# A change to a kernel

A Trainium2 kernel in raw Bass. Each change is traced through the code before it is run; then its result is given, and at the end why.

## The inputs

The reference program's inputs, by name, type and shape:

~~~text
x: float32 [2048, 128]
adj: float32 [2048, 2048]
L0_gnn_W_proj: float32 [128, 128]
L0_gnn_b_proj: float32 [128]
L0_gnn_W_gcn: float32 [128, 128]
L0_gnn_b_gcn: float32 [128]
L0_ffn_Wg: float32 [128, 8]
L0_ffn_bg: float32 [8]
L0_ffn_bias: float32 [8]
L0_ffn_W1: float32 [8, 128, 256]
L0_ffn_b1: float32 [8, 256]
L0_ffn_W2: float32 [8, 256, 128]
L0_ffn_b2: float32 [8, 128]
L1_gnn_w: float32 [128, 128]
L1_ffn_ln1_w: float32 [128]
L1_ffn_ln2_w: float32 [128]
L1_ffn_wq: float32 [128, 128]
L1_ffn_wk: float32 [64, 128]
L1_ffn_wv: float32 [64, 128]
L1_ffn_wo: float32 [128, 128]
L1_ffn_router_w: float32 [8, 128]
L1_ffn_w1: float32 [8, 341, 128]
L1_ffn_w2: float32 [8, 128, 341]
L1_ffn_w3: float32 [8, 341, 128]
~~~

## The kernel

This version passes the check below. Parts that the changes do not touch are left out, as marked.

~~~python
from contextlib import ExitStack
import concourse.bass as bass
from concourse import mybir
F32 = mybir.dt.float32
F16 = mybir.dt.float16
BF16 = mybir.dt.bfloat16
I32 = mybir.dt.int32
ALU = mybir.AluOpType
ACT = mybir.ActivationFunctionType
AX_X = mybir.AxisListType.X
P = 128
T = 2048
D = 128
NT = T // P
CW = 512
NC = T // CW
# ... lines 17 to 29 left out
GROUPS = len(GTS)
EARLY = GTS[0] + GTS[1]
FIRST = (2 * EARLY * P - E1 * (P - 1) + P - 1) // P
SLOTS = (2 * T + E1 * (P - 1)) // P
IDS = ((0, FIRST), (FIRST, SLOTS))
OPEN_END = 2 * EARLY + E1
BLOCKS = E1 * NT
EMPTY_ROWS = 8
RW = D + 2
W13 = 4 * H1
WSPLIT = W13 + 2 * 3 * D
NH = 4
NKV = 2
# ... lines 43 to 47 left out
class Chain:
# ... lines 49 to 60 left out
    def turn_ends(self, per):
        assert self.here == per, (self.here, per)
# ... lines 63 to 66 left out
def program(nc, x_in, adj_t, adj_in, w_proj, b_proj, w_gcn, b_gcn, f0_wg, f0_bg, f0_bias, f0_w1, f0_b1,
            f0_w2, f0_b2, g1_w, ln1, ln2, wq, wk, wv, wo, w_router, f1_w1, f1_w2, f1_w3, cos_t, sin_t, out):
    with ExitStack() as ctx:
# ... lines 70 to 73 left out
        A = sb("A", [P, NT, T])
# ... lines 75 to 77 left out
        R = sb("R", [P, 5 * T])
        xT = sb("xT", [P, T])
# ... lines 80 to 107 left out
        fbuf = R[:, 0:FB * T].rearrange("p (b t) -> p b t", b=FB)
        mbuf = R[:, FB * T:(FB + 1) * T].bitcast(BF16).rearrange("p (b t) -> p b t", b=2)
        h2T = R[:, 4 * T:5 * T]
        ROW_TILES = (xn[:, :, :].rearrange("p t d -> p (t d)"), xT[:, :], h2T)
        EARLY_ROWS = 13
        def row_buffer(i):
            return i % 3 if i < EARLY_ROWS else 2
        def row_tile(i):
            return ROW_TILES[row_buffer(i)]
        a_row, f_row, e_row, c_row = (R[:, n * T:(n + 1) * T] for n in range(4))
# ... lines 118 to 121 left out
        st_w1 = R[:, 0:512].rearrange("p (s h) -> p s h", s=2)
        st_w2 = R[:, 512:1024].rearrange("p (s k d) -> p s k d", s=2, k=K0)
        w1h = R[:, 1024:1280].bitcast(F16).rearrange("p (s h) -> p s h", s=2)
        w1l = R[:, 1280:1536].bitcast(F16).rearrange("p (s h) -> p s h", s=2)
        w2h = R[:, 1536:1792].bitcast(F16).rearrange("p (s k d) -> p s k d", s=2, k=K0)
        w2l = R[:, 1792:2048].bitcast(F16).rearrange("p (s k d) -> p s k d", s=2, k=K0)
        h32 = R[:, 2048:2048 + 4 * CW].rearrange("p (b t) -> p b t", b=4)
        o = 2048 + 4 * CW
        hh_hi = R[:, o:o + 4 * K0 * CW // 2].bitcast(F16).rearrange("p (b k t) -> p b k t", b=4, k=K0)
        o += 2 * K0 * CW
        hh_lo = R[:, o:o + 4 * K0 * CW // 2].bitcast(F16).rearrange("p (b k t) -> p b k t", b=4, k=K0)
# ... lines 133 to 135 left out
        xh, xl = G16[:, 0:T], G16[:, T:2 * T]
        assert o <= 5 * T
        hagg = R[:, 0:2 * CW].rearrange("p (b t) -> p b t", b=2)
        zs = R[:, 2 * CW:4 * CW].rearrange("p (b t) -> p b t", b=2)
        ez = R[:, 4 * CW:6 * CW].rearrange("p (b t) -> p b t", b=2)
        frow = R[:, 6 * CW:8 * CW].rearrange("p (b t) -> p b t", b=2)
        cos_sb = R[:, 2 * T:3 * T]
        sin_sb = R[:, 3 * T:4 * T]
        o = 4 * T
        wq32, wk32, wv32, wo32, wr32 = (R[:, o + a:o + b] for a, b in ((0, 128), (128, 192), (192, 256), (256, 384), (384, 392)))
        o += 392
        watt = R[:, o:o + 456].bitcast(F16).rearrange("p (s n) -> p s n", s=2)
        WQ, WQR, WK, WKR, WV, WR = 0, 128, 256, 320, 384, 448
        o += 456
        A16 = A[:, :, :].bitcast(F16)
        KQ = 3 * HD
        def slot(c, j, n=1):
            return A[:, j:j + n, CW * c:CW * c + CW]
        def half(c, j, k):
            return A16[:, j, 2 * CW * c + CW * k:2 * CW * c + CW * k + CW]
        def queries(c, h):
            return half(c, h // 2, h % 2)
        def keys(c, kv):
            return half(c, 2, kv)
        def values(t, kv):
            o = CW * (t // TPC) + NKV * HD * (t % TPC) + HD * kv
            return A[:, 3, o:o + HD]
        def q16(c, part):
            return half(c, 4, part)
        def k16(c, part):
            return half(c, 5, part)[0:NKV * HD]
        rope = slot(0, 6, 6)
        yT = A[:, 0, :].rearrange("p (c t) -> p c t", c=NC)
        o_sb = [A[:, 1, CW * c:CW * c + CW] for c in range(NC)]
        d_sb = [A[:, j, CW * c:CW * c + CW] for c, j in ((1, 14), (1, 15), (0, 14), (3, 15))]
        squares = A[:, 14, 0:CW].rearrange("p (t d) -> p t d", t=TPC)
        Pb = slot(3, 6, 8).rearrange("p (b h) t -> p b h t", b=2)
        THREE_FROM = 3 * TPC
        def probabilities(n, pair):
            b = n % 2 if n < THREE_FROM else n % 3
            if b == 2:
                return A[:, 4 + pair, 0:2 * CW].rearrange("p (h t) -> p h t", h=2)
            return Pb[:, b, 2 * pair:2 * pair + 2, :]
        def head_sums(c, pair):
            flat = G[:, :, :].rearrange("p t d -> p (t d)")
            return flat[:, 2 * CW * pair:2 * CW * (pair + 1)].rearrange("p (h t) -> p h t", h=2)
        o = 0
        pm = A[:, 15, o:o + NH * TPC * NC].rearrange("p (h q b) -> p h q b", h=NH, q=TPC)
        o += NH * TPC * NC
        m32 = A[:, 15, o:o + 16].rearrange("p (h q) -> p h q", h=NH)
        o = 4 * T + 848
        ident_b = R[:, o:o + 64].bitcast(BF16)
        ident_h = R[:, o + 64:o + 128].bitcast(F16)
        mask_ts = R[:, o + 128:o + 192].bitcast(BF16)
        mask_st = R[:, o + 192:o + 256].bitcast(BF16)
        neg_rows = R[0:NH * TPC, o + 256:o + 256 + 64 * NC].bitcast(F16).rearrange("p (c t) -> p c t", c=NC)
# ... lines 192 to 199 stand in the diff
        second_rows = R[:, NT * RW:2 * NT * RW].rearrange("p (t w) -> p t w", w=RW)
        ROWS_AT = 2 * NT * RW + 10 * NT * 8
# ... lines 202 to 210 stand in the diff
        assert ENDS[5] == FIRST and ENDS[-1] == SLOTS
        batch_of = [b for b, count in enumerate(BATCHES) for _ in range(count)]
        def slot_rows(n):
            return homes[n]
        def loaded_target(n):
            return slot_rows(n)[:, D + 1:D + 2].bitcast(I32)
        def loaded_targets(n, count):
            first = 0
            for size, home in HOMES:
                if first <= n < first + size:
                    assert n + count <= first + size
                    rows = home[:, RW * (n - first):RW * (n - first + count)].rearrange("p (s w) -> p s w", w=RW)
                    return rows[:, :, D + 1].bitcast(I32)
                first += size
        silu_sb = [A[:, 6 + n, 3 * CW:3 * CW + 3 * P] for n in range(2)]
        g32 = [A[:, 8 + n, 3 * CW:3 * CW + 3 * P] for n in range(2)]
        g16 = [A16[:, 10 + n // 2, 6 * CW + CW * (n % 2):6 * CW + CW * (n % 2) + 3 * P] for n in range(6)]
        g16 += [A16[:, 13, 7 * CW:7 * CW + 3 * P], g_last[:, :]]
        x16 = [A16[:, 13, 6 * CW + P * n:6 * CW + P * n + P] for n in range(4)]
# ... lines 230 to 236 stand in the diff
        def group_cols(g):
            o, v = 0, []
            for n in (TE[g], 2 * TE[g], TE[g] // 2, 2 * GTS[g], 2 * GTS[g]):
                v.append(free_cols(1 + g, o, n))
                o += n
            return v
        pos, hot_pos, many, pos_f, pos_i = zip(*(group_cols(g) for g in range(GROUPS)))
        many, pos_i = [v.bitcast(F16) for v in many], [v.bitcast(I32) for v in pos_i]
        taken = [free_cols(1, 128 + 8 * n, E1) for n in range(GROUPS)]
        table = lambda c, o, n: free_cols(c, o, n)[0:1]
        count, fulls, blocks, fresh, rise, ends_gap = (table(3, 128 + 8 * n, E1) for n in range(6))
        region_ends, region_steps, fresh_end = table(3, 176, 3 * E1), table(3, 200, 3 * E1), table(3, 224, E1)
        ids_of = lambda v: [v[:, a:b] for a, b in IDS]
        block_f, block_i = ids_of(table(0, 0, SLOTS)), ids_of(table(0, 40, SLOTS).bitcast(I32))
        o = 4 * T + 848 + 512
        lower_h, ones_h = R[:, o:o + 64].bitcast(F16), R[:, o + 64:o + 128].bitcast(F16)
        upto = R[:, o + 128:o + 192].rearrange("p (a b) -> p a b", b=E1)
        slot_no = R[0:1, o + 192:o + 192 + SLOTS]
        filled, touched = R[0:1, o + 256:o + 256 + EARLY], R[0:1, o + 272:o + 272 + NT]
        expert_no, region = R[:, o + 288:o + 296], R[:, o + 296:o + 304]
        scratch = A[0:1, 14, 2 * CW + H1 + 1:2 * CW + H1 + 1 + (SLOTS - FIRST) * 3 * E1]
        empty_rows = xn[:, :, :].rearrange("p t d -> p (t d)")[:, 0:EMPTY_ROWS * RW].rearrange("p (b w) -> p b w", w=RW)
        spare, target = R[:, o + 304:o + 304 + SLOTS].bitcast(I32), R[:, o + 344:o + 344 + SLOTS].bitcast(I32)
        assert o + 384 <= 5 * T
        xT16 = xT[:, :].bitcast(F16)
        xT16 = xT[:, :].bitcast(F16)
        lg1 = R[:, 2 * NT * RW:2 * NT * RW + 10 * NT * 8].rearrange("p (n t e) -> p n t e", n=10, e=8)
        th, tl = xT16[:, 0:T], xT16[:, T:2 * T]
        slots_in = nc.dram_tensor("slots_in", ((BLOCKS + 1) * P, RW), F32, kind="Internal").ap()
        slots_out = nc.dram_tensor("slots_out", (2 * T + SLOTS * P, D), F32, kind="Internal").ap()
        w_split = nc.dram_tensor("w_split", (E1 + 1, P, WSPLIT), F16, kind="Internal").ap()
        ps = ctx.enter_context(nc.psum_tensor("ps", [P, 8, CW], F32))
        s_x = [sem(f"x_chunk{g}_loaded") for g in range(NC)]
        s_first = sem("first_operands_loaded")
        s_small = sem("small_loaded")
        s_A = [sem(f"adj_tile_{j}_loaded") for j in range(NT)]
        s_const = sem("constants_made")
        s_cpool = sem("pool_steps")
        s_dve = sem("vector_steps")
        s_acts = sem("scalar_steps")
        s_var = sem("variance_ready")
        s_rstd = sem("rstd_ready")
        s_xn = sem("rows_normalised")
        s_xna = sem("rows_normalised_by_scalar")
# ... lines 281 to 298 left out
        s_row = [sem(f"adj_rows_in_buffer_{b}_loaded") for b in range(3)]
# ... lines 300 to 346 left out
        s_qr = sem("query_rotated")
        s_kr = sem("key_rotated")
        s_qhi = sem("query_high_ready")
        s_khi = sem("key_high_ready")
        s_V = sem("values_ready")
        s_qlo = sem("query_low_ready")
        s_klo = sem("key_low_ready")
        s_mc = sem("masks_made")
        s_stack = [sem(f"queries_keys_stacked_chunk{i}") for i in range(NC)]
        s_rm = sem("row_max_bank_filled")
        s_rmf = sem("row_max_bank_read")
        s_m = sem("row_max_ready")
        s_negT = sem("row_max_transposed")
        s_nrow = [sem(f"row_max_pair{j}_stacked") for j in range(NH // 2)]
        s_zero = sem("head_sums_cleared")
        s_den = sem("denominators_ready")
        s_sum = sem("probabilities_summed")
        s_st = sem("scores_ready")
        s_p = sem("probabilities_ready")
        s_pv = sem("probabilities_used")
        s_od = sem("attention_sums_copied")
        s_x4 = sem("attention_added")
        s_ms = sem("mean_square_ready")
        s_r2 = sem("rms_ready")
        s_fn = sem("router_rows_ready")
        s_tr1 = sem("layer1_rows_transposed")
        s_thi = sem("layer1_high_ready")
        s_tlo = sem("layer1_low_ready")
        s_route = sem("router_steps")
        s_re = sem("router_exp_ready")
        s_whi = sem("expert1_weights_high")
        s_wlo = sem("expert1_weights_low")
        s_h1 = sem("gate_unit_product")
        s_h3 = sem("up_unit_product")
        s_silu = sem("silu_ready")
        s_hh = sem("hidden1_ready")
        s_ghi = sem("hidden1_high")
        s_glo = sem("hidden1_low")
        s_y1 = sem("expert1_output")
        s_made = sem("slot_constants_made")
        s_sT = sem("slot_rows_transposed")
        s_sxh = sem("slot_rows_high")
        s_sxl = sem("slot_rows_low")
        s_yc = sem("slot_output_copied")
        s_fn2 = sem("second_rows_ready")
# ... lines 392 to 399 stand in the diff
        s_in = [sem(f"rows_scattered_{w}") for w in ("early", "late")]
        s_scat = [sem(f"outputs_scattered_{w}") for w in ("early", "late")]
        s_pairs = [s_x[2], s_row[2], s_x[0]]
        pairs_base = [AGAIN, 16 * sum(row_buffer(i) == 2 for i in range(NT)), AGAIN + 16 * (E1 // 2)]
        s_wst, s_pair = s_x[0:2], [None, *s_ld0, s_x[3], s_attw]
        steps = [(c, j) for c in range(NC) for j in [*range(TPC * c + TPC - 1, TPC * c - 1, -1), *range(TPC * c)]]
        def first_step(c, j):
            return j == TPC * c + TPC - 1
        def last_step(c, j):
            return j == (TPC * c - 1 if c else 0)
        def max_units(c):
            return [("max", t, h, b) for t in range(TPC * c, TPC * c + TPC) for h in range(NH) for b in range(c + 1)]
        def neg_units(c):
            return [("neg", c)]
        def filled_by_pe(what):
            return what[0] in ("max", "neg", "out", "tr", "logit", "rank", "w", "t", "qa", "qb", "ka", "kb", "v", "dt", "db")
        before = {(0, 0): [("w", 3)],
                  (0, 1): [("v", 2), ("qa", 2), ("qb", 2), ("qsum", 2)],
                  (0, 2): [("qlow", 2), ("ka", 2), ("kb", 2), ("ksum", 2)],
                  (0, 3): [("klow", 2)],
                  (1, 0): [("qa", 3), ("qb", 3), ("qsum", 3)],
                  (1, 1): [("qlow", 3), ("ka", 3), ("kb", 3), ("ksum", 3)],
                  (1, 2): [("klow", 3), ("v", 3)]}
        behind = {(0, 0): [("elu", 3), ("t", 2)], (0, 1): [("stat", 3)], (0, 2): [("rows1", 3)], (0, 3): [("t", 3)]}
        chain_units = {(1, 1): [("dt", 0)], (1, 2): [("db", 0)], (1, 3): [("out", 0), ("stats", 0)],
                       (1, 7): [("rows", 0)], (2, 1): [("tr", 0)], (2, 2): [("rows2", 0)], (2, 3): [("logit", 0)],
                       (2, 7): [("dt", 1)], (2, 8): [("db", 1)], (2, 11): [("choose", 0)],
                       (3, 0): [("dt", 2), ("out", 1), ("db", 2), ("exp", 0)],
                       (3, 1): [("out", 2), ("stats", 1), ("stats", 2), ("weigh", 0)],
                       (3, 2): [("rows", 1), ("rows", 2), ("rank", 0)], (3, 4): [("tr", 1), ("tr", 2)],
                       (3, 5): [("logit", 1), ("logit", 2), ("choose", 1), ("rows2", 1), ("rows2", 2)],
                       (3, 6): [("exp", 1), ("weigh", 1)], (3, 7): [("rank", 1)]}
        units_at = {}
        unit_no = {}
        unit_bank, bank_prev, unit_chunk, last_in = {}, {}, {}, {}
        def number(what, c, bank):
            unit_no[what] = len(unit_no)
            unit_bank[what], bank_prev[what], unit_chunk[what] = bank, last_in.get(bank), c
            last_in[bank] = unit_no[what]
        BANKS = (4, 5, 7)
        for what in max_units(0) + neg_units(0):
            number(what, 0, BANKS[len(unit_no) % 2])
        before_sums = []
        for c in range(NC):
            own = [step for step in steps if step[0] == c]
            todo = max_units(c + 1) if c + 1 < NC else []
            late = 1 if c == 1 else 0
            per_step = -(-len(todo) // (len(own) - 1 - late))
            for turn, step in enumerate(own):
                units = todo[(turn - late) * per_step:(turn + 1 - late) * per_step] if turn >= late else []
# ... lines 450 to 453 left out
                for what in units:
                    if filled_by_pe(what):
                        number(what, c, BANKS[len(unit_no) % 3] if c < NC - 1 else 4 + len(unit_no) % 2)
            before_sums.append(last_in[7])
        TAIL_BANK = 7
        last_of_steps = len(unit_no)
        for what in (("dt", NC - 1), ("db", NC - 1), ("out", NC - 1), ("tr", NC - 1), ("logit", NC - 1), ("rank", 2)):
# ... lines 461 to 464 left out
        for c in range(NC):
            mine = [n for n, step in enumerate(steps) if step[0] == c]
            pool_steps += mine[:-DIRECT[c]] if c < NC - 1 else []
        sum_no = {n: 2 * k for k, n in enumerate(pool_steps)}
        buffer_of = [n % 2 if n < THREE_FROM else n % 3 for n in range(len(steps))]
        last_user = {n: max(m for m in range(n) if buffer_of[m] == buffer_of[n]) for n in range(len(steps))
                     if buffer_of[n] in buffer_of[:n]}
        summed = [sum(2 for n in pool_steps if steps[n][0] <= c) for c in range(NC)]
# ... lines 473 to 480 left out
        inverse_rows = A[:, 14, 0:CW]
# ... lines 482 to 486 left out
        PACE = 2 * (len(steps) - len([c for c, _ in steps if c == NC - 1]) + 11)
# ... lines 488 to 518 left out
        def _(sp):
# ... lines 520 to 522 left out
            def load_rows(i):
# ... lines 524 to 531 left out
                sp.dma_start(row_tile(i), adj_in[i]).then_inc(s_row[row_buffer(i)], 16)
            ROWS_BEHIND = {3: (0,), 4: (1,), 6: (2,), 7: (3,), 9: (4,), 10: (5,), 12: (6,), 13: (7,), 15: (8, 9, 10, 11, 12, 13)}
            for j in range(NT):
                sp.dma_start(A[:, j, :], adj_t[j]).then_inc(s_A[j], 16)
# ... lines 536 to 560 left out
            sp.dma_start(slots_in[0:BLOCKS * P, :].rearrange("(k p b) w -> p k (b w)", p=P, b=EMPTY_ROWS),
                         empty_rows.rearrange("p b w -> p (b w)").unsqueeze(1).broadcast_to([P, whole_tiles, EMPTY_ROWS * RW])
# ... lines 563 to 565 left out
            for dst, src in ((cos_sb, cos_t), (sin_sb, sin_t)):
                for j in range(2):
                    sp.dma_start(dst[2 * HD * j:2 * HD * (j + 1), :], src.unsqueeze(1).broadcast_to([HD, 2, T])).then_inc(s_attw, 16)
# ... lines 569 to 577 left out
            def stack(c, of_queries):
                done, src, first, pairs, order = ((s_qlo, q16, 0, NH // 2, (0, 1, 0)) if of_queries else
                                                  (s_klo, k16, 2, NKV // 2, (0, 0, 1)))
                sp.wait_ge(done, c + 1)
                for n, part in enumerate(order):
                    for j in range(pairs):
                        sp.dma_start(A16[HD * n:HD * n + HD, first + j, 2 * CW * c:2 * CW * c + 2 * CW],
                                     src(c, part)[2 * HD * j:2 * HD * (j + 1)]).then_inc(s_stack[c], 16)
            def stack_row_max(c):
                sp.wait_ge(s_negT, c + 1)
                for j in range(NH // 2):
                    row = A16[KQ:KQ + 1, j, 2 * CW * c:2 * CW * c + 2 * CW]
# ... lines 590 to 610 left out
            stack(3, False)
            store_split(3)
            store_split(4)
            stack_row_max(2)
            stack_row_max(3)
            for e in (5, 6, 7):
                store_split(e)
            sp.dma_start(w_split[E1], split1[:, (E1 - 1) % 2]).then_inc(s_wst[(E1 - 1) % 2], 16)
            place = {}
            def read_blocks(b):
                g = 0 if ENDS[b] <= FIRST else 1
                o = ENDS[b] - BATCHES[b]
                i = o - IDS[g][0]
                if i == 0:
                    sp.wait_ge(s_route, BLOCKS_KNOWN[g])
                _, places = nc.values_load_multi_w_load_instructions(block_i[g][0:1, i:i + BATCHES[b]], (mybir.EngineType.SP,),
                                                                     min_val=0, max_val=BLOCKS, skip_runtime_bounds_check_because=CLAMPED)
                for n, v in zip(range(o, ENDS[b]), places):
                    place[n] = v
            def load_weights(n):
                if n >= WB:
                    sp.wait_ge(s_y1, n - WB + 1)
                sp.dma_start(w1s[n % WB], w_split[bass.ds(place[n] // NT, 1), :, :].rearrange("a p w -> (a p) w")
                             ).then_inc(s_w1l[n % WB], 16)
            blocks_in = slots_in.rearrange("(b p) w -> b p w", p=P)
            def load_slot_rows(b):
                g = 0 if ENDS[b] <= FIRST else 1
                o = ENDS[b] - BATCHES[b]
                if b >= XB:
                    sp.wait_ge(s_sT, ENDS[b - XB])
                if o == IDS[g][0]:
                    sp.wait_ge(s_in[g], 16 * 2 * (EARLY, NT - EARLY)[g])
                for n in range(o, ENDS[b]):
                    sp.dma_start(slot_rows(n), blocks_in[bass.ds(place[n], 1), :, :].rearrange("a p w -> (a p) w")
                                 ).then_inc(s_xr[b % XB], 16)
            def load_pairs(c):
                src = slots_out[2 * P * TPC * c:2 * P * TPC * (c + 1), :]
                sp.dma_start(pair_rows(c).rearrange("p (t w) -> p t w", t=TPC),
                             src.rearrange("(t p n) d -> p t (n d)", t=TPC, n=2)).then_inc(s_pairs[c], 16)
            def load_pairs_of_tile(q):
                t = TPC * (NC - 1) + q
                sp.dma_start(pair_rows(NC - 1)[:, 2 * D * q:2 * D * q + 2 * D],
                             slots_out[2 * P * t:2 * P * (t + 1), :].rearrange("(p n) d -> p (n d)", n=2)).then_inc(s_pair[1 + q], 16)
            for b in range(4):
# ... lines 655 to 676 stand in the diff
            sp.wait_ge(s_scat[1], 16 * (SLOTS - OPEN_END))
            for q in range(TPC):
                load_pairs_of_tile(q)
            for q in range(0, TPC, 2):
                sp.wait_ge(s_fin, NC + q)
                sp.dma_start(out[:, TPC * (NC - 1) + q, :], x[:, TPC * (NC - 1) + q, :]).then_inc(s_out, 16)
            sp.wait_ge(s_out, 16 * (NC - 1 + TPC))
        @block.gpsimd
        def _(pool):
            chain = Chain(pool, s_cpool)
            pool.memset(neg_half[:, :], -0.5)
            pool.memset(ones[:, :], 1.0)
            for n, v in enumerate((SW, 1.0, SH)):
                pool.memset(factor[:, n:n + 1], v)
            pool.memset(ones_b[:, :], 1.0)
            chain(pool.memset(ident[:, :], 0.0))
            pool.affine_select(out=ident[:, :], in_=ident[:, :], compare_op=ALU.not_equal, fill=1.0, base=0,
                               pattern=[[-1, P]], channel_multiplier=1).then_inc(s_const, 1)
            pool.iota(rev[:, :, :], pattern=[[0, NT], [-1, 8]], base=8, channel_multiplier=0,
                      allow_small_or_imprecise_dtypes=True).then_inc(s_const, 1)
            def inverse_root(n, g):
                pool.wait_ge(s_var, n)
                pool.tensor_tensor(rstd[:, TPC * g:TPC * g + TPC], ve[:, TPC * g:TPC * g + TPC],
                                   neg_half[:, 0:TPC], ALU.pow).then_inc(s_rstd, 1)
            for g in range(NC):
                inverse_root(g + 1, g)
            for g in range(ON_SCALAR):
                w = slice(TPC * g, TPC * g + TPC)
                pool.wait_ge(s_var, NC + g + 1)
                chain(pool.tensor_tensor(rstd[:, w], ve[:, w], neg_half[:, 0:TPC], ALU.pow))
                chain(pool.tensor_scalar(dis[:, w], rstd[:, w], -1.0, None, ALU.mult))
                pool.tensor_tensor(rd[:, w], mv[:, w, 0], dis[:, w], ALU.mult).then_inc(s_rstd, 1)
            for g in range(ON_SCALAR, NC):
                inverse_root(NC + g + 1, g)
            def times(out, v, n):
                f = factor[:, n:n + 1]
                if len(v.shape) == 3:
                    f = f.unsqueeze(2)
                return pool.tensor_tensor(out, v, f.broadcast_to(list(v.shape)), ALU.mult)
            def split_expert0(s, count, free):
                pool.wait_ge(s_ld0[s], 48 * count)
                times(st_w1[:, s], st_w1[:, s], 0)
                chain(times(flat0(st_w2, s), flat0(st_w2, s), 0))
                if free is not None:
# ... lines 721 to 730 left out
            pool.iota(empty_rows[:, :, D + 1].bitcast(I32), pattern=[[0, EMPTY_ROWS]], base=2 * T + SLOTS * P,
# ... lines 732 to 767 left out
            pool.iota(slot_no, pattern=[[1, SLOTS]], base=0, **whole)
            pool.iota(spare, pattern=[[P, SLOTS]], base=2 * T, channel_multiplier=1).then_inc(s_made, 1)
            def rows_root(g):
# ... lines 771 to 775 left out
                for kv in range(NKV):
# ... lines 777 to 791 left out
            def add_to_sums(n):
                c, j = steps[n]
# ... lines 794 to 817 left out
            for n in pool_steps:
                c, turn = steps[n][0], n - 2 * steps[n][0] * (steps[n][0] + 1)
# ... lines 820 to 836 left out
            def scatter_rows(g, t, which):
                late = int(g == GROUPS - 1)
                pool.indirect_dma_start(out=slots_in[:, :],
                                        out_offset=bass.IndirectOffsetOnAxis(ap=pos_i[g][:, GTS[g] * which + t:GTS[g] * which + t + 1], axis=0),
                                        in_=row_of(which, TILES[g].start + t), in_offset=None, bounds_check=BLOCKS * P - 1).then_inc(s_in[late], 16)
# ... lines 842 to 844 left out
            def scatter_output(n):
                g = 0 if n < OPEN_END else 1
                pool.wait_ge(s_yc, n + 1)
                pool.indirect_dma_start(out=slots_out[:, :],
                                        out_offset=bass.IndirectOffsetOnAxis(ap=loaded_target(n) if n < FIRST else target[:, n:n + 1], axis=0),
                                        in_=slot_out(n), in_offset=None,
                                        bounds_check=2 * T + SLOTS * P - 1).then_inc(s_scat[g], 16)
# ... lines 852 to 856 left out
            pool.wait_ge(s_empty, AGAIN + 32)
            def scatter_group(g):
                pool.wait_ge(s_route, ROUTE_BASE[g] + POSITIONED)
                for t in range(GTS[g]):
                    for which in range(2):
                        if g == 1:
                            pool.wait_ge(s_p, min(2 * len(steps), PACE + (4 * (2 * t + which)) // 5))
# ... lines 864 to 884 left out
            for n in range(OUT_FIRST, SLOTS):
# ... lines 886 to 890 left out
        def _(act):
# ... lines 892 to 899 left out
            def row_sums(i):
                act.wait_ge(s_row[row_buffer(i)], 16 * sum(row_buffer(k) == row_buffer(i) for k in range(i + 1)))
# ... lines 902 to 992 left out
            def values_and_high_keys(c):
                act.wait_ge(s_vp, c + 1)
                act.activation(A[:, 3, CW * c:CW * c + TPC * NKV * HD], ps[:, 3, 0:TPC * NKV * HD],
                               ACT.Copy, scale=1.0 / (SX * SW)).then_inc(s_V, 1)
                high_keys(c)
            def high_keys(c):
                act.wait_ge(s_kr, c + 1)
                act.activation(k16(c, 0), rope[0:NKV * HD, 5, :], ACT.Copy).then_inc(s_khi, 1)
# ... lines 1001 to 1013 left out
            def high_of_rows(c):
                act.wait_ge(s_rm, unit_no[("tr", c)] + 1)
# ... lines 1016 to 1023 left out
            def row_squares():
                c = NC - 1
                act.wait_ge(s_rmf, unit_no[("out", c)] + 1)
# ... lines 1027 to 1029 left out
                last.then_inc(s_squares, 1)
# ... lines 1031 to 1033 left out
            def high_weights(e):
                act.wait_ge(s_ld1[e % 2], AGAIN + 64 * (e // 2 + 1))
                if e >= 2:
                    act.wait_ge(s_wst[e % 2], AGAIN + 16 * (e // 2))
# ... lines 1038 to 1047 left out
            for n, (c, j) in enumerate(steps):
                t0 = max(0, P * (j - TPC * c))
                for pair in range(2):
                    act.wait_ge(s_st, 2 * n + pair + 1)
                    if n in last_user:
                        act.wait_ge(s_pv, last_user[n] + 1)
# ... lines 1054 to 1057 left out
                for what in units_at[(c, j)]:
                    if what[0] == "t":
                        act.wait_ge(s_rm, unit_no[what] + 1)
# ... lines 1061 to 1077 left out
                if last_step(c, j):
                    act.wait_ge(s_den, min(c + 1, NC - 1))
                    act.wait_ge(s_pv, n + 1)
# ... lines 1081 to 1099 left out
            for k in range(SLOTS):
                if k == 1:
                    high_of_rows(NC - 1)
                if k + 1 < SLOTS:
# ... lines 1104 to 1111 left out
            high_hidden(SLOTS - 1)
            for n in range(SLOTS - 4, SLOTS):
# ... lines 1114 to 1121 left out
        def _(pe):
# ... lines 1123 to 1278 left out
            def aggregate(c, tiles):
                if c >= 2:
                    pe.wait_ge(s_hagg, c - 1)
                for j in tiles:
# ... lines 1283 to 1299 left out
                    last = pe.matmul(ps[:, c % 2, :], G[:, j, :], A[:, j, CW * c:CW * c + CW],
# ... lines 1301 to 1330 left out
            def value_products(bank, c):
                for q in range(TPC):
                    t = TPC * c + q
                    for n, (a, b) in enumerate(((th, 0), (tl, 0), (th, 1))):
                        last = pe.matmul(bank[:, NKV * HD * q:NKV * HD * (q + 1)], a[:, P * t:P * t + P],
# ... lines 1336 to 1338 left out
            def key_value_products(c):
                value_products(ps[:, 3, :], c).then_inc(s_vp, 1)
                pe.wait_ge(s_qr, c + 1)
                product3(ps[0:NKV * HD, 6, :], WK, WKR, c)
                product3(ps[0:NKV * HD, 7, :], WKR, WV, c).then_inc(s_kp, 1)
            early = max_units(0) + neg_units(0)
            EARLY_AT = {3: (0, 4), 5: (4, 8), 7: (8, 10), 9: (10, 12), 10: (12, 14), 11: (14, 16), 13: (16, 17)}
            assert len(early) == 17
            def unit(what):
                n, bank = unit_no[what], unit_bank[what]
                if unit_chunk[what] == NC:
                    pe.wait_ge(s_rmf, n)
                elif bank_prev[what] is not None:
                    pe.wait_ge(s_rmf, bank_prev[what] + 1)
# ... lines 1353 to 1356 left out
                if what[0] == "max":
                    _, t, h, b = what
                    if (t % TPC, h, b) == (0, 0, 0):
                        pe.wait_ge(s_stack[t // TPC], 16 * 3 * (NH + NKV) // 2)
# ... lines 1361 to 1366 left out
                    last = pe.matmul(ps[:, bank, 0:width], queries(t // TPC, h)[0:KQ, P * (t % TPC):P * (t % TPC) + P],
                                     keys(b, h // (NH // NKV))[0:KQ, 0:width], start=not diagonal, stop=True,
                                     skip_group_check=True)
                elif what[0] == "neg":
                    c = what[1]
                    pe.wait_ge(s_m, c + 1)
                    last = pe.transpose(ps[0:NH * TPC, bank, 0:P], m32[:, :, :].rearrange("p h q -> p (h q)"), ident[:, :])
# ... lines 1374 to 1378 left out
                elif what[0] == "db":
                    pe.wait_ge(s_rmf, unit_no[("dt", what[1])] + 1)
                    for q in range(TPC):
                        last = pe.transpose(ps[:, bank, P * q:P * q + P], inverse_rows[:, P * q:P * q + P], ident[:, :])
                elif what[0] == "out":
                    c = what[1]
                    pe.wait_ge(s_rmf, unit_no[("db", c)] + 1)
# ... lines 1386 to 1416 left out
                elif what[0] in COLUMNS:
                    c = what[1]
                    pe.wait_ge(s_rmf, unit_no[("t", c)] + 1)
                    w0, w1 = COLUMNS[what[0]]
                    last = product3(ps[0:w1 - w0, bank, :], w0, w1, c)
                elif what[0] == "v":
                    c = what[1]
                    pe.wait_ge(s_rmf, unit_no[("t", c)] + 1)
                    last = value_products(ps[:, bank, :], c)
                else:
                    c = what[1]
                    pe.wait_ge(s_rmf, unit_no[("tr", c)] + 1)
# ... lines 1429 to 1440 left out
            def scores(n, h):
                pair = h // 2
                c, j = steps[n]
# ... lines 1444 to 1453 left out
                last = pe.matmul(ps[:, h, t0:CW], keys(j // TPC, h // (NH // NKV))[0:KQ + 1, P * (j % TPC):P * (j % TPC) + P],
# ... lines 1455 to 1457 left out
            def head_products(bank, c, j, weights, source, t0, start, stop):
                for h in range(NH):
# ... lines 1460 to 1462 left out
            def times_values(n):
                c, j = steps[n]
                t0 = max(0, P * (j - TPC * c))
                pe.wait_ge(s_p, 2 * n + 2)
                if first_step(c, j) and c >= 2:
                    pe.wait_ge(s_rmf, unit_no[("v", c)] + 1)
                if first_step(c, j) and c:
                    pe.wait_ge(s_od, c)
                last = head_products(6, c, j, lambda h: values(j, h // (NH // NKV)), lambda pair: probabilities(n, pair), t0,
                                     first_step(c, j), last_step(c, j))
                if n in sum_no:
                    last.then_inc(s_pv, 1)
            def denominators(n):
                c, j = steps[n]
                t0 = max(0, P * (j - TPC * c))
                one = lambda h: ones[:, :]
                direct = lambda m, start: head_products(7, c, j, one, lambda pair: probabilities(m, pair),
                                                        max(0, P * (steps[m][1] - TPC * c)), start, False)
                sums = lambda start, stop: head_products(7, c, j, one, lambda pair: head_sums(c, pair), 0, start, stop)
                if c == NC - 1:
                    last = head_products(7, c, j, one, lambda pair: probabilities(n, pair), t0, first_step(c, j),
                                         last_step(c, j))
                    last.then_inc(s_pv, 1)
                elif last_step(c, j):
                    pe.wait_ge(s_rmf, before_sums[c] + 1)
                    for m in range(n + 1 - DIRECT[c], n + 1):
                        last = direct(m, m == n + 1 - DIRECT[c])
                    last.then_inc(s_pv, DIRECT[c])
# ... lines 1491 to 1497 left out
            for h in range(NH):
                scores(0, h)
            for n, step in enumerate(steps):
                todo = [what for what in units_at[step] if filled_by_pe(what)]
                ends = last_step(*step) and n + 1 < len(steps)
# ... lines 1503 to 1512 left out
                for part in order:
# ... lines 1514 to 1522 left out
                    elif part in range(NH) and n + 1 < len(steps):
                        scores(n + 1, part)
            def rows_there(b):
                return AGAIN + 16 * sum(BATCHES[b % XB:b + 1:XB])
            def slot_transpose(n):
                pe.wait_ge(s_xr[batch_of[n] % XB], rows_there(batch_of[n]))
                if n == 0:
                    pe.wait_ge(s_rmf, last_of_steps)
# ... lines 1531 to 1535 left out
            def hidden1(n):
                pe.wait_ge(s_w1l[n % WB], weights_base[n % WB] + 16 * (n // WB + 1))
                pe.wait_ge(s_sxl, n + 1)
                hi, lo = x16[2 * (n % 2)], x16[2 * (n % 2) + 1]
                for m, (bank, free, ready) in enumerate(((GATE_BANK, s_silu, s_h1), (UP_BANK, s_hh, s_h3))):
                    if n < 2:
                        pe.wait_ge(s_p, 2 * len(steps))
                    else:
                        pe.wait_ge(free, n - 1)
                    for k, (k0, r) in enumerate(KS1):
                        for i, (part, a) in enumerate(((0, hi), (0, lo), (1, hi))):
                            w = r if m else P
                            o = H1 * m + k0
                            last = pe.matmul(ps[0:w, bank + n % 2, P * k:P * k + P], w1s[n % WB][:, 2 * H1 * part + o:2 * H1 * part + o + w], a,
                                             start=i == 0, stop=i == 2, skip_group_check=True)
                    last.then_inc(ready, 1)
            def output1(n):
                pe.wait_ge(s_glo, n + 1)
                if n < 2:
                    pe.wait_ge(s_rmf, last_of_steps)
# ... lines 1556 to 1559 left out
                for k, (_, r) in enumerate(KS1):
                    for a, part in ((hi, 0), (hi, 1), (lo, 0)):
                        o = W13 + 3 * D * part + D * k
                        last = pe.matmul(ps[:, Y_BANK + n % 2, 0:P], a[0:r, P * k:P * k + P],
                                         w1s[n % WB][0:r, o:o + D], start=i == 0, stop=i == 8)
                        i += 1
                last.then_inc(s_y1, 1)
            for what in ("dt", "db", "out"):
                unit((what, NC - 1))
            slot_transpose(0)
            for k in range(SLOTS + 3):
                if k + 1 < SLOTS:
                    slot_transpose(k + 1)
                if k < SLOTS:
# ... lines 1574 to 1583 left out
        def _(dve):
# ... lines 1585 to 1611 left out
            def square(j):
                dve.wait_ge(s_A[j], 16)
# ... lines 1614 to 1616 left out
                dve.scalar_tensor_tensor(out=fbuf[:, j % FB, :], in0=A[:, j, :], scalar=0.0, in1=A[:, j, :],
# ... lines 1618 to 1788 left out
            dve.wait_ge(s_attw, AGAIN + 16 * (2 * 2 + 5))
# ... lines 1790 to 1792 left out
            for part in range(2):
                for a, b, n in ((WQ, WQR, NH), (WK, WKR, NKV)):
# ... lines 1795 to 1819 left out
            def layer1_rows(c):
# ... lines 1821 to 1828 left out
                if c == 0:
                    dve.wait_ge(s_empty, AGAIN + 32)
# ... lines 1831 to 1836 left out
            of_keys = (NKV * HD, 3, s_kp, s_kr, s_khi, s_klo, k16)
# ... lines 1838 to 1851 left out
            def position(step, w, g):
# ... lines 1853 to 1855 left out
                if step == 23:
                    dve.wait_ge(s_rm, unit_no[("rank", g)] + 1)
# ... lines 1858 to 1860 left out
                if step == 25:
                    dve.sem_inc(s_rmf, 1)
# ... lines 1863 to 1873 left out
            def early_table(step):
                n, m = FIRST, E1
# ... lines 1876 to 1941 left out
            def route(step, w, n):
# ... lines 1943 to 1953 left out
                if step == 0:
                    dve.wait_ge(s_rmf, unit_no[("logit", (w.stop - 1) // TPC)] + 1)
# ... lines 1956 to 1998 left out
            def unit(what):
                if filled_by_pe(what):
                    n, bank = unit_no[what], unit_bank[what]
                    dve.wait_ge(s_rm, n + 1)
                if what[0] == "max":
                    _, t, h, b = what
                    width = P * (t % TPC + 1) if b == t // TPC else CW
                    dve.reduce_max(pm[:, h, t % TPC, b:b + 1], ps[:, bank, 0:width], AX_X).then_inc(s_rmf, 1)
                    c = t // TPC
                    if what == max_units(c)[-1]:
                        dve.wait_ge(s_rmf, n + 1)
                        dve.reduce_max(m32[:, :, :], pm[:, :, :, 0:c + 1], AX_X).then_inc(s_m, 1)
                        dve.wait_ge(s_m, c + 1)
                elif what[0] == "neg":
                    c = what[1]
                    dve.tensor_scalar(neg_rows[:, c, :], ps[0:NH * TPC, bank, 0:P], -1.0 / 16.0, None, ALU.mult).then_inc(s_rmf, 1)
                    dve.wait_ge(s_rmf, n + 1)
                    dve.sem_inc(s_negT, 1)
                elif what[0] == "out":
                    c = what[1]
                    dve.tensor_tensor(rows(xn, c), ps[:, bank, :], rows(xn, c), ALU.add).then_inc(s_rmf, 1)
                    dve.wait_ge(s_rmf, n + 1)
                elif what[0] == "dt":
                    inverse = ps[:, bank, :].rearrange("p (q h d) -> p q h d", q=TPC, h=NH)[:, :, :, 0]
                    chain(dve.reciprocal(inverse, inverse))
                    dve.tensor_copy(inverse_rows.rearrange("p (q h d) -> p q h d", q=TPC, h=NH),
                                    inverse.unsqueeze(3).broadcast_to([P, TPC, NH, HD])).then_inc(s_rmf, 1)
                elif what[0] == "db":
                    c = what[1]
                    dve.tensor_tensor(yT[:, c, :], ps[:, bank, :], o_sb[c], ALU.mult).then_inc(s_rmf, 1)
# ... lines 2029 to 2032 left out
                elif what[0] == "tr":
# ... lines 2034 to 2038 left out
                    dve.scalar_tensor_tensor(out=tl[:, CW * c:CW * c + CW], in0=ps[:, bank, :], scalar=SX,
                                             in1=th[:, CW * c:CW * c + CW], op0=ALU.mult, op1=ALU.subtract).then_inc(s_rmf, 1)
                elif what[0] == "w":
                    scaled_product(what[1], bank).then_inc(s_rmf, 1)
                    dve.wait_ge(s_rmf, n + 1)
# ... lines 2044 to 2050 left out
                elif what[0] == "t":
                    c = what[1]
                    dve.wait_ge(s_thi, c + 1)
                    dve.scalar_tensor_tensor(out=tl[:, CW * c:CW * c + CW], in0=ps[:, bank, :], scalar=SX,
                                             in1=th[:, CW * c:CW * c + CW], op0=ALU.mult, op1=ALU.subtract).then_inc(s_rmf, 1)
                elif what[0] in ("qa", "qb", "ka", "kb"):
                    c = what[1]
                    parts, b0 = (P, 0) if what[0][0] == "q" else (NKV * HD, 3)
                    swapped = what[0][1] == "b"
                    table = sin_sb if swapped else cos_sb
                    dve.scalar_tensor_tensor(out=rope[0:parts, b0 + swapped, :], in0=ps[0:parts, bank, :],
                                             scalar=SQ / (SX * SW), in1=table[0:parts, CW * c:CW * c + CW],
                                             op0=ALU.mult, op1=ALU.mult).then_inc(s_rmf, 1)
                elif what[0] in ("qsum", "ksum"):
                    parts, b0, done = (P, 0, s_qr) if what[0][0] == "q" else (NKV * HD, 3, s_kr)
                    dve.wait_ge(s_rmf, unit_no[(what[0][0] + "b", what[1])] + 1)
                    dve.tensor_tensor(rope[0:parts, b0 + 2, :], rope[0:parts, b0, :], rope[0:parts, b0 + 1, :],
                                      ALU.add).then_inc(done, 1)
                elif what[0] in ("qlow", "klow"):
                    c = what[1]
                    parts, b0, high_done, low_done, dst = ((P, 0, s_qhi, s_qlo, q16) if what[0][0] == "q" else
                                                           (NKV * HD, 3, s_khi, s_klo, k16))
# ... lines 2073 to 2075 left out
                elif what[0] == "v":
                    c = what[1]
                    dve.tensor_scalar(A[:, 3, CW * c:CW * c + TPC * NKV * HD], ps[:, bank, 0:TPC * NKV * HD],
                                      1.0 / (SX * SW), None, ALU.mult).then_inc(s_rmf, 1)
                elif what[0] == "logit":
                    c = what[1]
                    dve.tensor_scalar(lg1[:, 0, TPC * c:TPC * c + TPC], ps[:, bank, 0:8 * TPC].rearrange("p (t e) -> p t e", e=8),
                                      1.0 / (SX * SW), None, ALU.mult).then_inc(s_rmf, 1)
# ... lines 2084 to 2104 left out
            def mean_square(g):
                w = slice(TPC * g, TPC * g + TPC)
                dve.wait_ge(s_squares, SQUARES + 1)
# ... lines 2108 to 2134 left out
            for step in steps:
# ... lines 2136 to 2150 left out
            def slot_low(n):
                dve.wait_ge(s_sxh, n + 1)
                count = BATCHES[batch_of[n]]
                if n >= FIRST and n == ENDS[batch_of[n]] - count:
# ... lines 2155 to 2164 left out
            dve.wait_ge(s_pv, len(steps))
            chain(dve.tensor_copy(o_sb[NC - 1], ps[:, 6, :]))
            for what in ("dt", "db", "out"):
# ... lines 2168 to 2171 left out
            for k in range(SLOTS):
                if k >= 1:
                    hidden(k - 1)
                if k + 1 < SLOTS:
# ... lines 2176 to 2185 left out
            hidden(SLOTS - 1)
            low_hidden(SLOTS - 1)
            def add_pairs_of_tile(q):
                before = (16 * 3 * (E0 // 2), 16 * 3 * (E0 // 2), AGAIN, AGAIN + 16 * (2 * 2 + 5))[q]
# ... lines 2190 to 2202 left out
def lay_out(a):
# ... lines 2204 to 2207 left out
    emb = np.outer(np.arange(T, dtype=np.float32), np.concatenate([freq, freq]))
    col = lambda v: v.reshape(P, 1)
    pairs = lambda v: v.reshape(-1, 2, HD, D).transpose(0, 2, 1, 3).reshape(-1, D).T
    d = {
        "x_in": rows(a["x"]), "adj_t": a["adj"].T.reshape(NT, P, T), "adj_in": a["adj"].reshape(NT, P, T),
# ... lines 2213 to 2217 left out
        "wq": pairs(a["L1_ffn_wq"]), "wk": pairs(a["L1_ffn_wk"]), "wv": a["L1_ffn_wv"].T, "wo": a["L1_ffn_wo"].T,
        "w_router": a["L1_ffn_router_w"].T, "f1_w1": a["L1_ffn_w1"].transpose(0, 2, 1),
        "f1_w2": a["L1_ffn_w2"].transpose(0, 2, 1), "f1_w3": a["L1_ffn_w3"].transpose(0, 2, 1),
        "cos_t": np.cos(emb).T, "sin_t": np.sin(emb).T,
    }
    return {k: np.ascontiguousarray(v) for k, v in d.items()}
def kernel(**inputs):
# ... lines 2225 to 2234 left out
    return np.ascontiguousarray(r.results[0]["out"].transpose(1, 0, 2).reshape(T, D))
~~~

## The check

Each version is built for the chip and then run in the instruction-level simulator with its race detector on. The run must end, and the outputs must be finite and agree with the reference within bounds. A version can fail by a data race, a semaphore race, a deadlock, NaN or inf, wrong values, a read of memory that it has not written, or a refusal by the build. The simulator fills memory that was never written with NaN and refuses most reads of bytes that still belong to an earlier tile.

## Change 1, to the kernel above

~~~diff
--- before.py
+++ after.py
@@ -192,8 +192,8 @@
         v13 = A[:, 6:8, CW:CW + 2 * H1].rearrange("p s (m h) -> p s m h", m=2)
         v2 = A[:, 8:10, CW:CW + 3 * D].rearrange("p s (k d) -> p s k d", k=3)
         split1 = A16[:, 12:14, 0:WSPLIT]
-        WB = 8
-        w1s = [A16[:, 6 + n, 0:WSPLIT] for n in range(WB)]
+        WB, EARLY_WB = 12, 8
+        w1s = [A16[:, j, 0:WSPLIT] for j in (*range(6, 14), 15, 14, 4, 5)]
         first_part = lambda part: slice(2 * H1 * part, 2 * H1 * part + 2 * H1)
         second_part = lambda part: slice(W13 + 3 * D * part, W13 + 3 * D * part + 3 * D)
         first_rows = R[:, 0:NT * RW].rearrange("p (t w) -> p t w", w=RW)
@@ -202,9 +202,9 @@
         def row_of(which, t):
             return (second_rows if which else first_rows)[:, t, :]
         G_flat = G[:, :, :].rearrange("p t d -> p (t d)")
-        HOMES = [(15, G_flat), (6, A[:, 4, 2 * CW:]), (4, A[:, 5, 2 * CW:]), (14, R[:, ROWS_AT:])]
+        HOMES = [(15, G_flat), (6, A[:, 4, T - 6 * RW:]), (4, A[:, 5, T - 4 * RW:]), (14, R[:, ROWS_AT:])]
         homes = [home[:, RW * n:RW * n + RW] for count, home in HOMES for n in range(count)]
-        assert len(homes) == SLOTS and ROWS_AT + HOMES[-1][0] * RW <= 4 * T
+        assert WSPLIT // 2 <= T - 6 * RW and len(homes) == SLOTS and ROWS_AT + HOMES[-1][0] * RW <= 4 * T
         XB = 6
         BATCHES = (1, 2, 3, 3, 4, 4, 1, 3, 4, 4, 4, 4, 2)
         ENDS = [sum(BATCHES[:b + 1]) for b in range(len(BATCHES))]
@@ -230,7 +230,9 @@
         def slot_out(n):
             return A[:, n // 16, P * (n % 16):P * (n % 16) + P]
         def pair_rows(c):
-            return A[:, 14 + c // 2, 2 * CW * (c % 2):2 * CW * (c % 2) + 2 * CW]
+            n = OPEN_END - NC - 1 + c
+            assert SLOTS - WB <= n < OPEN_END
+            return A[:, 6 + n % WB, 0:2 * CW]
         def free_cols(c, a, n):
             return A[:, 3, CW * c + CW // 2 + a:CW * c + CW // 2 + a + n]
         TE = [gt * E1 for gt in GTS]
@@ -392,8 +394,9 @@
         s_fin = sem("pairs_added")
         AGAIN = 16
         CLAMPED = "an early block is full and lies in its expert's region, a late one is bounded by the table's last step"
-        weights_base = [*[AGAIN] * 6, *[16 * sum(row_buffer(i) == b for i in range(NT)) for b in range(2)]]
-        s_xr, s_w1l = [*s_A[0:4], s_A[10], s_A[15]], [*s_A[4:10], *s_row[0:2]]
+        STACKED = 16 * 3 * (NH + NKV) // 2
+        weights_base = [*[AGAIN] * 6, *[16 * sum(row_buffer(i) == b for i in range(NT)) for b in range(2)], *[STACKED] * NC]
+        s_xr, s_w1l = [*s_A[0:4], s_A[10], s_A[15]], [*s_A[4:10], *s_row[0:2], *s_stack]
         assert len(s_xr) == XB and len(s_w1l) == WB
         s_squares, SQUARES = s_first, 16 * 3
         s_empty, s_ld1, s_attw = s_A[11], s_A[12:14], s_A[14]
@@ -655,22 +658,34 @@
                 read_blocks(b)
             for s in range(2):
                 sp.wait_ge(s_wst[s], AGAIN + 16 * (E1 // 2 + s))
-            for n in range(WB):
+            for n in range(EARLY_WB):
                 load_weights(n)
+            for b in range(4, batch_of[FIRST]):
+                read_blocks(b)
             sp.wait_ge(s_negT, NC)
             sp.wait_ge(s_od, NC - 1)
             for b in range(4):
                 load_slot_rows(b)
-            for n in range(WB, ENDS[3]):
+            sp.wait_ge(s_pv, len(steps))
+            sp.wait_ge(s_squares, SQUARES + 1)
+            sp.wait_ge(s_rmf, unit_no[("db", NC - 1)] + 1)
+            for b in range(4, batch_of[FIRST]):
+                for n in range(EARLY_WB + 2 * (b - 4), EARLY_WB + 2 * (b - 3)):
+                    load_weights(n)
+                load_slot_rows(b)
+            for n in range(WB, FIRST):
                 load_weights(n)
-            for b in range(4, len(BATCHES)):
+            late = batch_of[FIRST]
+            for b in range(late, len(BATCHES)):
                 read_blocks(b)
-                if ENDS[b] - BATCHES[b] == FIRST:
+                if b == late:
                     load_weights(FIRST)
                 load_slot_rows(b)
-                for n in range(ENDS[b] - BATCHES[b], ENDS[b]):
-                    if n != FIRST:
+                if b > late + 1:
+                    for n in range(ENDS[b - 2], ENDS[b - 1]):
                         load_weights(n)
+            for n in range(ENDS[-2], SLOTS):
+                load_weights(n)
             sp.wait_ge(s_scat[0], 16 * OPEN_END)
             for c in range(NC - 1):
                 load_pairs(c)
~~~

### Trace

1. The diff, hunk by hunk.
 - Hunk 1: `WB` goes from 8 to 12 with `EARLY_WB` 8. `w1s` becomes A tiles 6..13, 15, 14, 4, 5, fp16 columns 0:WSPLIT.
 - Hunk 2: the slot-row homes in A4 and A5 move to the tiles' ends.
 - Hunk 3: `pair_rows(c)` moves from A14/A15 to tile `6 + n % WB`, columns 0:1024.
 - Hunk 4: `weights_base` and `s_w1l` gain four entries, `s_stack[0..3]` with base `STACKED`.
 - Hunk 5: the SP queue order of `read_blocks`, `load_weights` and `load_slot_rows` changes. Three waits are added: `s_pv`, `s_squares`, `s_rmf`.

2. Constants. T=2048 and `NT`=16. `E1` is 8, because `upto` and `expert_no` are 8 wide. `SLOTS` = (4096+1016)//128 = 39, and the homes give 15+6+4+14 = 39. `ENDS` = 1,3,6,9,13,17,18,21,25,29,33,37,39, so `FIRST` = 17 = `ENDS[5]`. EARLY = 12 gives (3072-889)//128 = 17, so `OPEN_END` = 24+8 = 32 and `batch_of[17]` = 6. RW = 130. `KS1` has three pieces, so H1 is at most 384 and WSPLIT//2 = 2*H1+384 is at most 1152 fp32 columns. T-6*RW = 1268 and T-4*RW = 1528, so the new assert holds, and rows and weights in A4/A5 do not meet.

3. Does any load go missing or come twice? Early: 0..7, then b=4 gives 8,9 and b=5 gives 10,11, then `range(WB, FIRST)` gives 12..16. Late: b=6 gives 17. b=7 gives none, since `b > late + 1` is false. b=8 gives ENDS[6]..ENDS[7] = 18..20, b=9 gives 21..24, b=10 25..28, b=11 29..32, b=12 33..36, and the tail gives 37,38. Each slot is loaded once, and each `place[n]` is read first: batches 4 and 5 before slot 9's weights, batch b-1 one trip before its weights. Seventeen block values are now held on SP at once; the Trainium skill does not say how many registers an engine has, and no line shown bounds them.

4. Semaphore values. `stack` makes 3 parts times 2 pairs for queries and 3 times 1 for keys: 9 DMAs, 144 on `s_stack[c]`. `STACKED` = 16*3*6//2 = 144. `hidden1(8)` waits 144+16, `hidden1(20)` 144+32, `hidden1(32)` 144+48. Can a weight DMA satisfy the old wait for 144? The PE's "max" unit waited for it long before. SP issues weight 8 only after `s_negT` reaches 4 and `s_pv` reaches 40, both after all four waits. Two loads on one semaphore are separated by `s_y1 >= n-WB+1`, which follows the PE's wait for the former load. The skill's warning about two DMAs in flight sharing a semaphore is met.

5. Are A4/A5 columns 0..1152 free at slots 10 and 11? Earlier users are `q16`/`k16`, read by the stacking DMAs, and the third probability buffer `A[:, 4 + pair, 0:2 * CW]`. The stackings were awaited by the PE before the max units that precede `s_negT`. The third buffer serves n=14,17,...,38. `s_pv` reaches 40 on the denominators of n=39. The Trainium skill's TensorE page says matmuls start and complete in program order, so both uses of n=38 on the PE are over, even if `times_values(39)` comes afterwards: 39%3=0 lies in `Pb`, A6..13 columns 1536 and up. Pool sums belong only to chunks 0..2, and their denominators must precede chunk 3. `sp.wait_ge(s_pv, len(steps))`, with 4+8+12+16 = 40 steps, closes this.

6. Is A15 free at slot 8? `pm` occupies columns 0..63 and `m32` 64..79. Their last reader is the "neg" transpose of chunk 3, and SP has waited `s_negT` = NC. `d_sb[1]` at 512:1024 is read by ("dt",1), long before. `d_sb[3]` is at 1536:2048, outside the weights.

7. Is A14 free at slot 9? `d_sb[0]` is at 512:1024, `d_sb[2]` at 0:512; `inverse_rows` and `squares` are at 0:512. The last `inverse_rows` reader is the PE's ("db",3), and DVE's `s_rmf` increment for db follows its PE output. SP waits exactly that. The last writer of `squares` is the ScalarE `row_squares`, after ("out",3), with `last.then_inc(s_squares, 1)`; the skill's ScalarE queue is strict FIFO, so the last activation covers the earlier ones. Could DVE still read `squares` in `mean_square` after the same semaphore? Those lines are left out. The `last` in `row_squares` fits a per-tile loop with accumulator outputs, making `squares` a dump; the printed lines show no reader. `scratch` starts at 1025+H1, and 2*H1+384 is below that for H1 up to 640, so the late table is safe.

8. Do hidden-unit buffers in A6..13 collide? `silu_sb`, `g32`, `g16`, `x16` all start at fp32 column 1536. They stay clear of weights and pair rows.

9. Pair rows: n = 27+c gives 27..30, n%12 = 3..6, tiles A9..A12, whose `w1s` indices are also 3..6. Slot 27+12 = 39 does not exist, so these are last users. SP waits `s_scat[0]` = 16*32, which follows `s_yc` and `s_y1` of slots 0..31. Late slots 32..38 use indices 8,9,10,11,0,1,2, that is A15, A14, A4, A5, A6, A7, A8: disjoint from A9..A12.

10. Deadlock? SP holds rows 9 and up behind `s_pv`, `s_squares` and db. Rows 0..8 and weights 0..7 are already issued; the PE runs dt, db, out before slot work, so none of the three needs slot 9. ACT's exact place for `row_squares` is left out, but `high_of_rows(NC - 1)` stands at k=1, and slots 0..8 are served. Late: weight 17 waits `s_y1` 6, rows b=8 `s_sT` 6, weight 24 `s_y1` 13, rows b=12 (slots 37,38) `s_sT` 18 behind weight 32's `s_y1` 21. With y1(n) about three trips behind `hidden1(n)`, weight n waits for slot n-12 and rows 33..36 wait behind weight 28's y1 17. Every wait is behind the PE's need, so no cycle forms.

11. Weighing. No printed line yields a fault. The riskiest new access is the weight load of slot 9 into A14 over `inverse_rows` and `squares`, closed by the `s_squares` and `s_rmf` db waits unless an unseen DVE read of `squares` follows. The forecast is a pass.

Verdict before the run: it passes the check (chance of passing: 75 in 100).

### Result

The version passed the check. It also gave the right result on a Trainium2 chip.

## Why change 1 passed

A near version failed with a data race:

~~~text
RaceCondition: Single-core race (core 0)
WRITE(A) without proper synchronization with prior op READ(A) which is PE instruction #3297, but this WRITE is only synchronized with PE instructions through #3248. The current op is SDMA packets on HWDGE queue of SP (qSPDynamicHW) engines 0,1,2,3,4,5,6,7,8,9,10,11,12,13,14,15 (#234 on engine 0).
Prior Instruction I-6907 :  PE Matmult out=[dt.float32@ps_set+2560:[[4096, 128], [1, 128]]] in=[dt.float16@A_set+58708:[[65536, 128], [1, 128]], dt.float16@A_set+48640:[[65536, 128], [1, 128]]] start_tensor_calc=False stop_tensor_calc=False tile_size=(128, 128) tile_position=(0, 0) 
[cut]
~~~

From that version to this one:

~~~diff
--- before.py
+++ after.py
@@ -231,5 +231,7 @@
             return A[:, n // 16, P * (n % 16):P * (n % 16) + P]
         def pair_rows(c):
-            return A[:, 14 + c // 2, 2 * CW * (c % 2):2 * CW * (c % 2) + 2 * CW]
+            n = OPEN_END - NC - 1 + c
+            assert SLOTS - WB <= n < OPEN_END
+            return A[:, 6 + n % WB, 0:2 * CW]
         def free_cols(c, a, n):
             return A[:, 3, CW * c + CW // 2 + a:CW * c + CW // 2 + a + n]
~~~

The easiest place to break was the pair rows. `load_pairs` starts behind `sp.wait_ge(s_scat[0], 16 * OPEN_END)`, which covers the outputs of slots 0 to 31 only, while slots 32 to 38 may still be computing. With twelve weight buffers those slots use indices 8, 9, 10, 11, 0, 1, 2: tiles A15, A14, A4, A5, A6, A7, A8.

The near version kept the pair rows in A14 and A15. Its message fits slot 33. The PE operand at `58708` is 14 × 4096 + 1364, so it lies in A14, and `48640` is `g16[3]` in A11. The output is PSUM bank 5. The slots that use A14 are 9, 21 and 33. The DMA is likely `load_pairs(0)`, since its columns 0 to 1023 are fp16 columns 0 to 2047 and include 1364, while `load_pairs(1)` starts at fp16 column 2048. The write was ordered with the PE only through #3248, before #3297.

Now `return A[:, 6 + n % WB, 0:2 * CW]` with n = 27 to 30 gives A9 to A12. Their last weight users are slots 27 to 30, and the existing wait covers those. The assert `SLOTS - WB <= n < OPEN_END` states both needs: 27 <= n < 32. The rule, that a write must be ordered after the last read, comes from the message.

The trace in hindsight. The forecast was right. Step 9 decided it: pair rows in A9 to A12 have slots 27 to 30 as last users, and the slots still running have their weights in other tiles. Step 11 gave slot 9's load into A14 as the riskiest access; the near run broke on A14 too, but at the pair rows.

Step 10 is false in "slots 0..8 are served": before the three new waits only weights 0 to 7 are issued, and slot 8's load follows them with b=4. Slots 0 to 7 have both rows and weights. Step 8 is loose in "all start at fp32 column 1536": that is the lowest start among those buffers in A, and `g16[3]`, for one, starts at 1792; its conclusion stands.

Steps 7 and 10 rested on left-out lines: readers of `squares`, and where ScalarE issues `row_squares`. Step 3 left open how many values SP can hold. The pass settles these for the build and the simulated run.

To carry over. When weight buffers are added to a ring and a later load reuses their memory, list the slots still running when that load's wait is met, and check that none of them maps to the reused tiles.
